# A change to a kernel

A Trainium2 kernel in raw Bass. Each change is traced through the code before it is run; then its result is given, and at the end why.

## The inputs

The reference program's inputs, by name, type and shape:

~~~text
L0_attn_a_x: float32 [4, 2048, 256]
L0_attn_a_W: float32 [256, 256]
L0_attn_a_b: float32 [256]
L0_attn_b_Wq: float32 [1024, 256]
L0_attn_b_bq: float32 [1024]
L0_attn_b_Wk: float32 [1024, 256]
L0_attn_b_bk: float32 [1024]
L0_attn_b_Wv: float32 [1024, 256]
L0_attn_b_bv: float32 [1024]
L0_attn_b_Wo: float32 [256, 1024]
L0_attn_b_bo: float32 [256]
L0_ffn_W_r: float32 [256, 256]
L0_ffn_W_k: float32 [256, 256]
L0_ffn_W_v: float32 [256, 256]
L0_ffn_mu_r: float32 [256]
L0_ffn_mu_k: float32 [256]
~~~

## The kernel

This version passes the check below. Parts that the changes do not touch are left out, as marked.

~~~python
from contextlib import ExitStack
import concourse.bass as bass
import numpy as np
from concourse import mybir
# ... lines 5 to 10 stand in the diff
P = 128
BATCH, SEQ, C = 4, 2048, 256
NBLK = BATCH * SEQ // P
BPB = SEQ // P
CK = C // P
EPS = 1e-5
HEADS, HD = 16, 64
QKV = HEADS * HD
GROUP = 4
NG = HEADS // GROUP
# ... lines 21 to 26 stand in the diff
    def __call__(self, sem, count):
        if not isinstance(count, int) or count > 0:
            self.eng.wait_ge(sem, count)
def identity(nc, pool, tile, made, n=1):
    nc.gpsimd.memset(tile[:, :], 0.0).then_inc(made, 1)
    pool.wait_ge(made, n)
    nc.gpsimd.affine_select(out=tile[:, :], in_=tile[:, :], compare_op=ALU.not_equal, fill=1.0,
                            base=0, pattern=[[-1, P]], channel_multiplier=1).then_inc(made, 1)
def ffn_constants(nc, stack):
    def sb(what, shape, dt=F32):
        return stack.enter_context(nc.sbuf_tensor(f"ffn_{what}", shape, dt))
    return (sb("w_h", [P, 3, CK, C], F32R), sb("w_l", [P, 3, CK, C], F32R), sb("mu", [P, 2, CK]), sb("ident", [P, P]))
def ffn_phase(nc, sems, name, x_in, x_out, tiles, weights=None, value=None):
# ... lines 40 to 47 left out
    def sem(what):
        return sems.enter_context(nc.semaphore(f"{name}_{what}"))
    with ExitStack() as mem:
        def sb(what, shape, dt=F32):
            return mem.enter_context(nc.sbuf_tensor(f"{name}_{what}", shape, dt))
        def bank(what):
            return mem.enter_context(nc.psum_tensor(f"{name}_{what}", [P, 2, 512], F32))
        x_raw = sb("x_raw", [P, 2, CB, C])
        x = sb("x", [P, SLOTS, CB, C])
        x_new = sb("x_new", [P, 2, CB, C])
        xn = sb("xn", [P, CB, C])
# ... lines 59 to 64 left out
        carrier = sb("carrier", [P, 1])
# ... lines 66 to 75 left out
        gate = sb("gate", [P, 2, 2 * C])
        gated = sb("gated", [P, 2, 2 * C])
        if weights is not None:
            w_raw = sb("w_raw", [P, 3, CK, C])
        w_h, w_l, mu, ident = tiles
# ... lines 81 to 89 left out
        w_high = sem("w_high")
        w_low = sem("w_low")
# ... lines 92 to 112 left out
        x_made = sem("x_made")
        if value is not None:
            value_wt, value_b = value
            wa = sb("wa", [P, CK, C])
            ba = sb("ba", [P, C])
            vb = sb("vb", [P, BATCH, C])
# ... lines 119 to 128 left out
            value_now = sb("value_now", [P, C])
            value_now_made = sem("value_now_made")
        def chunk(ap, c):
            return ap[:, bass.ts(c, CB), :]
# ... lines 133 to 145 left out
        def _(sp):
            need = Need(sp)
            if value is not None:
# ... lines 149 to 159 left out
            def batch(sp, b):
                for s in range(CPB):
                    c = b * CPB + s
                    if before(b, s):
                        sp.wait_ge(x_made, c)
# ... lines 165 to 169 left out
            sp.wait_ge(x_made, CHUNKS)
# ... lines 171 to 174 left out
        def _(pool):
# ... lines 176 to 179 left out
            if weights is not None:
                identity(nc, pool, ident, ident_made, 3)
            pool.wait_ge(ident_made, 2)
            def inverse_std(n, made):
                nc.gpsimd.tensor_tensor(veps[:, :], mv[:, :, 1], eps[:, :], ALU.add).then_inc(veps_made, 1)
                pool.wait_ge(veps_made, n)
                nc.gpsimd.tensor_tensor(rstd[:, :], veps[:, :], power[:, :], ALU.pow).then_inc(made, 1)
            first = 1 if value is not None else 0
            if value is not None:
                pool.wait_ge(va_mv, 1)
                inverse_std(1, va_rstd)
            def next_value(b):
                if value is not None:
                    nc.gpsimd.tensor_copy(value_now[:, :], vb[:, b, :]).then_inc(value_now_made, 1)
            def take(b, slot, loads):
                if value is None:
                    return
                pool.wait_ge(load[slot % 2], 16 * loads)
                pool.wait_ge(value_now_made, b + 1)
                row = value_now[:, :].unsqueeze(1).broadcast_to([P, CB, C])
                nc.gpsimd.tensor_tensor(x[:, slot, :, :], x_raw[:, slot % 2, :, :], row,
                                        ALU.add).then_inc(valued, 1)
# ... lines 202 to 205 left out
            def step_of(c, s):
                pool.wait_ge(xt_made, c + 1)
                need(mix_made, 2 * c)
                for k in range(CK):
                    nc.gpsimd.tensor_tensor(step[:, k, :], xt[:, s % 2, k, 1:N + 1], xt[:, s % 2, k, 0:N],
                                            ALU.subtract).then_inc(step_made, 1)
            if value is not None:
# ... lines 213 to 220 left out
            def add_gated(c, s):
                need(stored[s % 2], 16 * (c // 2) if isinstance(c, int) else 8 * (c - s % 2))
                for h in range(2):
                    pool.wait_ge(gated_made, 2 * c + h + 1)
                    flat = lambda tile: tile.rearrange("p (h a) c -> p h (a c)", h=2)[:, h]
                    last = nc.gpsimd.tensor_tensor(flat(x_new[:, s % 2, :, :]), flat(x[:, s % SLOTS, :, :]),
                                                   gated[:, h, :], ALU.add)
                last.then_inc(x_made, 1)
            def batch(pool, b):
                for s in range(CPB):
# ... lines 231 to 235 left out
                    if remain(b, s, 3) and s == 1 and value is not None:
# ... lines 237 to 239 left out
                    if remain(b, s, 3):
                        ahead = b + (s + 3) // CPB
                        if s == 1 and value is not None:
                            next_value(ahead)
                        if value is not None:
                            need(x_made, c)
# ... lines 246 to 249 left out
        def _(dve):
            need = Need(dve)
            def moments(src, n, made):
                for j in range(CB):
                    last = nc.vector.bn_stats(stats[:, j, :], src[:, j, :])
                last.then_inc(stats_made, 1)
                dve.wait_ge(stats_made, n)
                nc.vector.memset(carrier[:, :], 0.0)
# ... lines 258 to 260 left out
            def normalize(src, made):
                for j in range(CB):
                    last = nc.vector.tensor_scalar(xn[:, j, :], src[:, j, :], mv[:, j, 0:1], rstd[:, j:j + 1],
                                                   ALU.subtract, ALU.mult)
                last.then_inc(made, 1)
            first = 1 if value is not None else 0
            if value is not None:
# ... lines 268 to 271 left out
            if weights is not None:
                dve.wait_ge(consts, 16 * 5)
                dve.wait_ge(w_high, 1)
                nc.vector.tensor_tensor(w_l[:, :, :, :], w_raw[:, :, :, :], w_h[:, :, :, :].bitcast(F32),
                                        ALU.subtract).then_inc(w_low, 1)
            if value is not None:
                for b in range(BATCH):
                    dve.wait_ge(va_done, b + 1)
                    nc.vector.tensor_tensor(vb[:, b, :], (k_ps, v_ps)[b // 2][:, b % 2, 0:C],
                                            ba[:, :], ALU.add).then_inc(vb_made, 1)
            def moments_of(c, slot):
# ... lines 283 to 285 left out
                moments(x[:, slot, :, :], c + 1 + first, mv_made)
            def normalize_of(c, slot):
                dve.wait_ge(rstd_made, c + 1)
                need(t_done, c)
                if value is not None:
                    dve.wait_ge(va_t, BATCH)
                normalize(x[:, slot, :, :], xn_made)
            def mix_of(c, s):
                need(mixh_made, 2 * c)
                need(mixl_made, 2 * c)
                for k in range(CK):
                    dve.wait_ge(step_made, CK * c + k + 1)
                    for m in (K, R):
                        last = nc.vector.scalar_tensor_tensor(
                            mix[:, m, k, :], step[:, k, :], mu[:, m, k:k + 1], xt[:, s % 2, k, 0:N],
                            ALU.mult, ALU.add)
                        if k == CK - 1:
                            last.then_inc(mix_made, 1)
            def mix_low(c, n):
# ... lines 305 to 307 left out
                nc.vector.tensor_tensor(mix_l[:, m, :, :], mix[:, m, :, :], mix_h[:, m, :, :].bitcast(F32),
                                        ALU.subtract).then_inc(mixl_made, 1)
# ... lines 310 to 316 left out
            def act_low(c):
                for m in range(CK):
                    dve.wait_ge(acth_made, CK * c + m + 1)
                    need(v_done, 2 * c)
                    nc.vector.tensor_tensor(act_l[:, m, :], act[:, m, :], act_h[:, m, :].bitcast(F32),
                                            ALU.subtract).then_inc(actl_made, 1)
            def gate_value(c):
                need(x_made, c)
                for h in range(2):
                    dve.wait_ge(gate_made, 2 * c + h + 1)
                    dve.wait_ge(v_done, 2 * c + h + 1)
                    nc.vector.tensor_tensor(gated[:, h, :], v_ps[:, h, :], gate[:, h, :],
                                            ALU.mult).then_inc(gated_made, 1)
# ... lines 330 to 348 left out
        def _(act_e):
            need = Need(act_e)
            if value is not None:
                act_e.dma_start(wa[:, :, :], value_wt.rearrange("(k p) c -> p k c", p=P)).then_inc(wa_in, 16)
                act_e.dma_start(ba[:, :], value_b.partition_broadcast(P)).then_inc(wa_in, 16)
            if weights is not None:
# ... lines 355 to 360 left out
                nc.scalar.activation(w_h[:, :, :, :], w_raw[:, :, :, :], ACT.Copy).then_inc(w_high, 1)
            if value is not None:
                act_e.wait_ge(va_t, BATCH)
                for b in range(BATCH):
                    nc.scalar.activation(mix[:, b // 2, :, (b % 2) * P:(b % 2 + 1) * P],
                                         t_ps[:, :, b * P:(b + 1) * P], ACT.Copy).then_inc(va_xt, 1)
            def transposed(c, s):
# ... lines 368 to 375 left out
                nc.scalar.activation(xt[:, s % 2, :, 0:1], before, ACT.Copy)
                nc.scalar.activation(xt[:, s % 2, :, 1:N + 1], t_ps[:, :, :], ACT.Copy).then_inc(xt_made, 1)
            def mix_high(c, n):
# ... lines 379 to 381 left out
                nc.scalar.activation(mix_h[:, m, :, :], mix[:, m, :, :], ACT.Copy).then_inc(mixh_made, 1)
            def act_high(c, m):
                act_e.wait_ge(act_made, CK * c + m + 1)
                need(v_done, 2 * c)
                nc.scalar.activation(act_h[:, m, :], act[:, m, :], ACT.Copy).then_inc(acth_made, 1)
            def take(slot, loads):
                act_e.wait_ge(load[slot % 2], 16 * loads)
                nc.scalar.activation(x[:, slot, :, :], x_raw[:, slot % 2, :, :], ACT.Copy).then_inc(valued, 1)
            if value is None:
# ... lines 391 to 396 left out
            def batch(act_e, b):
                for s in range(CPB):
# ... lines 399 to 420 left out
                    if value is None and remain(b, s, 3):
                        ahead = b + (s + 3) // CPB
                        need(x_made, c)
# ... lines 424 to 426 left out
        def _(pe):
            need = Need(pe)
            w_parts = (w_h, w_l)
            if weights is not None:
                pe.wait_ge(ident_made, 4)
            if value is not None:
# ... lines 433 to 440 left out
                for b in range(BATCH):
                    for k in range(CK):
                        last = nc.tensor.matmul((k_ps, v_ps)[b // 2][:, b % 2, 0:C],
# ... lines 444 to 455 left out
            if weights is not None:
                pe.wait_ge(w_low, 1)
            def values(c):
                pe.wait_ge(actl_made, CK * (c + 1))
                for h in range(2):
                    need(gated_made, 2 * (c - 1) + h + 1)
                    if value is not None and isinstance(c, int) and c == 0:
                        pe.wait_ge(vb_made, BATCH)
                    for j in range(2):
                        t = (2 * h + j) * P
                        for n, (wp, xp) in enumerate(TERMS):
                            for k in range(CK):
                                last = nc.tensor.matmul(
                                    v_ps[:, h, j * C:(j + 1) * C],
# ... lines 470 to 472 left out
            def batch(pe, b):
                for s in range(CPB):
# ... lines 475 to 490 left out
                    for h in range(2):
                        need(gate_made, 2 * (c - 1) + h + 1)
                        for j in range(2):
                            t = (2 * h + j) * P
                            for n, (wp, xp) in enumerate(TERMS):
                                for k in range(CK):
                                    last = nc.tensor.matmul(
                                        r_ps[:, h, j * C:(j + 1) * C],
# ... lines 499 to 503 left out
def attention_phase(nc, sems, x_in, x_out, wq_t, wk_t, wv, wo_t, bq, bk, bv, bo, cos, sin, sin_neg):
    AHEAD = 2
    WCOLS = 8
    VE = HD + 1
    HI, LO = 0, 1
    TERMS = ((HI, HI), (HI, LO), (LO, HI))
    QC, KC, VC = 0, QKV, 2 * QKV
    def sem(what):
        return sems.enter_context(nc.semaphore(f"at_{what}"))
    with ExitStack() as mem:
        def sb(what, shape, dt=F32):
# ... lines 515 to 524 stand in the diff
        nsin_sb = sb("nsin", [P, BPB, HD // 2])
        bias = sb("bias", [P, 2 * QKV])
        bv_cols = sb("bv_cols", [P, WCOLS])
        out_bias = sb("out_bias", [P, C])
# ... lines 529 to 534 stand in the diff
        x_ln = sb("x_ln", [P, 2, C])
        x_res = sb("x_res", [P, 2, C])
        stats = sb("stats", [P, 6])
        mv = sb("mv", [P, 2])
        veps = sb("veps", [P, 1])
        power = sb("power", [P, 1])
        eps = sb("eps", [P, 1])
        carrier = sb("carrier", [P, 2])
# ... lines 543 to 550 stand in the diff
        k_rope = sb("k_rope", [P, 2, 512])
        q_rope = sb("q_rope", [P, 2, 512])
        qt_h = sb("qt_h", [P, WCOLS, P], F32R)
        qt_l = sb("qt_l", [P, WCOLS, P], F32R)
        kt_h = sb("kt_h", [P, WCOLS, 2, P], F32R)
        kt_l = sb("kt_l", [P, WCOLS, 2, P], F32R)
        v_h = sb("v_h", [P, 2, HEADS, VE], F16)
# ... lines 558 to 572 stand in the diff
        tb = [pb(f"tb{n}", [P, 512]) for n in range(3)]
        tab_in = sem("tab_in")
        raw_in = [sem("raw_in0"), sem("raw_in1")]
        made = sem("made")
# ... lines 577 to 582 stand in the diff
        wo_scaled = sem("wo_scaled")
        bv_made = sem("bv_made")
        ob_done = sem("ob_done")
        out_bias_made = sem("out_bias_made")
        res_biased = sem("res_biased")
        wt_done = sem("wt_done")
        wt_high = sem("wt_high")
        wt_low = sem("wt_low")
# ... lines 591 to 614 left out
        kt_low = sem("kt_low")
        qt_high = sem("qt_high")
        qt_low = sem("qt_low")
        vp_done = sem("vp_done")
        v_high = sem("v_high")
# ... lines 620 to 626 stand in the diff
        pt_low = sem("pt_low")
        pv_done = sem("pv_done")
        inv_made = sem("inv_made")
        ctx_made = sem("ctx_made")
        tc_done = sem("tc_done")
# ... lines 632 to 634 left out
        x_made = sem("x_made")
# ... lines 636 to 638 left out
        LOW = {"pt": pt_low, "tc": ct_low, "tk": kt_low, "tq": qt_low, "tx": xt_low}
# ... lines 640 to 644 left out
        def low_count(what, i, n):
            return {"pt": 2 * NG * i + n + 1, "tc": 2 * (i - 1) + n + 1, "tk": 2 * (i + 1) + n + 1,
# ... lines 647 to 649 left out
        def wait_turn(pe, what, n, i):
            at = TURNS.index((what, n)) - 3
            step = i
            while True:
                if at < 0:
                    at, step = at + len(TURNS), step - 1
                if isinstance(step, int) and step < 0:
                    pe.wait_ge(qt_low, 2)
# ... lines 658 to 677 left out
        def _(sp):
# ... lines 679 to 681 left out
            def weights(n, ap):
                need(w_free, n - 1)
                sp.dma_start(raw[:, n % 2, :].rearrange("p (a b) -> p a b", a=ap.shape[0] // P),
                             ap.rearrange("(k p) c -> p k c", p=P)).then_inc(raw_in[n % 2], 16)
            weights(0, wk_t)
            weights(1, wq_t)
            tables = [(cos_sb[:, :, :], cos), (sin_sb[:, :, :], sin), (nsin_sb[:, :, :], sin_neg),
                      (bv_cols[:, :], bv), (out_bias[:, :], bo.partition_broadcast(P)),
                      (bias[:, 0:QKV], bq.partition_broadcast(P)), (bias[:, QKV:], bk.partition_broadcast(P))]
            for dst, src in tables:
                sp.dma_start(dst, src).then_inc(tab_in, 16)
            weights(2, wv)
            weights(3, wo_t)
            def pair(sp, j):
                for s in range(2):
# ... lines 697 to 701 left out
                    sp.dma_start(x_res[:, s, :], x_in[:, i, :]).then_inc(res_in[s], 16)
                    if exists(j, s - 1):
                        sp.wait_ge(x_made, i)
                        sp.dma_start(x_out[:, i - 1, :], x_res[:, 1 - s, :]).then_inc(stored[1 - s], 16)
            over_pairs(pair)(sp)
            sp.wait_ge(x_made, NBLK)
            sp.dma_start(x_out[:, NBLK - 1, :], x_res[:, 1, :]).then_inc(stored[1], 16)
# ... lines 709 to 711 left out
        def _(pool):
            need = Need(pool)
            def inverse_std(t):
                pool.wait_ge(mv_made, t + 1)
                need(xn_made, t)
                nc.gpsimd.tensor_tensor(veps[:, :], mv[:, 1:2], eps[:, :], ALU.add).then_inc(veps_made, 1)
# ... lines 718 to 721 left out
            nc.gpsimd.memset(masks[:, :, :], 0.0).then_inc(made, 1)
            identity(nc, pool, ident, made, 2)
            inverse_std(0)
            past = dict(compare_op=ALU.is_ge, fill=MASKED, base=0, pattern=[[1, P]], channel_multiplier=-1)
            own = dict(compare_op=ALU.is_ge, fill=MASKED, base=0, pattern=[[-1, P]], channel_multiplier=1)
            nc.gpsimd.memset(masks[:, 0, P:2 * P], MASKED).then_inc(made, 1)
            for m, half, kind in ((0, 0, own), (1, 0, own), (1, 1, past), (2, 0, past), (2, 1, own)):
                part = masks[:, m, half * P:(half + 1) * P]
                nc.gpsimd.affine_select(out=part, in_=part, **kind).then_inc(made, 1)
            nc.gpsimd.memset(kt_h[:, :, 1, :].bitcast(F32), 0.0).then_inc(made, 1)
# ... lines 732 to 736 left out
            nc.gpsimd.tensor_copy(mask_even[:, :], masks[:, 0, :]).then_inc(made, 1)
            def rope(f, ch, n, kind):
                biased_by, by, rope_sb, roped, transposed = kind
                is_q = int(rope_sb is q_rope)
                nth = 4 * f + 2 * is_q + ch + 1
                if not is_q:
                    pool.wait_ge(k_copied, 2 * f + ch + 1)
                    nc.gpsimd.tensor_tensor(proj[:, ch, :], proj[:, ch, :],
                                            bias[:, QKV + ch * 512:QKV + ch * 512 + 512], ALU.add).then_inc(k_biased, 1)
                pool.wait_ge(biased_by, 2 * f + ch + 1)
                nc.gpsimd.tensor_tensor(pool_carrier[:, :], eps[:, :], eps[:, :], ALU.add)
                part = lambda tile: tile[:, ch, :].rearrange("p (h d) -> p h d", d=HD // 2)
                nc.gpsimd.tensor_tensor(part(by_cos), part(proj), cos_sb[:, n, :].unsqueeze(1).broadcast_to(
                    [P, 16, HD // 2]), ALU.mult).then_inc(cos_made, 1)
                pool.wait_ge(cos_made, nth)
                pool.wait_ge(by, 2 * f + ch + 1)
                need(transposed, 2 * (f - 1) + ch + 1)
                nc.gpsimd.tensor_tensor(rope_sb[:, ch, :], by_cos[:, ch, :], by_sin[:, ch, :],
# ... lines 755 to 768 stand in the diff
                    if exists(j, s + 2):
                        inverse_std(i + 2)
                    pool.wait_ge(res_in[s], count(j, s))
                    pool.wait_ge(out_bias_made, 1)
                    nc.gpsimd.tensor_tensor(x_res[:, s, :], x_res[:, s, :], out_bias[:, :],
                                            ALU.add).then_inc(res_biased, 1)
                    if exists(j, s + 1):
                        for ch in range(2):
                            rope(i + 1, ch, (i + 1) % BPB, queries)
                    if exists(j, s + 2):
                        for ch in range(2):
                            rope(i + 2, ch, (i + 2) % BPB, keys)
            over_pairs(pair)(pool)
        @block.vector
        def _(dve):
            need = Need(dve)
            def moments(t, slot, loaded):
                dve.wait_ge(ln_in[slot], loaded)
                nc.vector.bn_stats(stats[:, :], x_ln[:, slot, :]).then_inc(stats_made, 1)
                dve.wait_ge(stats_made, t + 1)
                need(rstd_made, t)
                nc.vector.memset(carrier[:, 0:1], 0.0)
                nc.vector.bn_aggr(mv[:, :], stats[:, :]).then_inc(mv_made, 1)
            def normalize(t, slot):
                dve.wait_ge(rstd_made, t + 1)
# ... lines 794 to 801 stand in the diff
                low(xt_l[:, slot, :, :], bank[:, 0:C].rearrange("p (k t) -> p k t", k=CK),
                    xt_h[:, slot, :, :], xt_low)
            def sines(f, ch, n, biased, by):
                dve.wait_ge(biased, 2 * f + ch + 1)
                halves = proj[:, ch, :].rearrange("p (h e d) -> p e h d", e=2, d=HD // 2)
                out = by_sin[:, ch, :].rearrange("p (h e d) -> p e h d", e=2, d=HD // 2)
                for e, table in enumerate((nsin_sb, sin_sb)):
                    t = table[:, n, :].unsqueeze(1).broadcast_to([P, 8, HD // 2])
                    last = nc.vector.tensor_tensor(out[:, e], halves[:, 1 - e], t, ALU.mult)
# ... lines 811 to 815 left out
            def query_bias(f, ch):
                if isinstance(f, int) and f == 0:
                    dve.wait_ge(tab_in, 16 * 7)
                dve.wait_ge(q_done, 2 * f + ch + 1)
                dve.wait_ge(k_roped, 2 * f + ch + 1)
                nc.vector.tensor_tensor(proj[:, ch, :], pr_ps[:, ch, :], bias[:, ch * 512:ch * 512 + 512],
                                        ALU.add).then_inc(q_biased, 1)
# ... lines 823 to 852 stand in the diff
            dve.wait_ge(raw_in[0], 32)
            wv_raw = raw[:, 0, :].rearrange("p (a c) -> p a c", a=WCOLS)
            nc.vector.tensor_reduce(wsum[:, :], wv_raw, AX.X, ALU.add,
                                    apply_absolute_value=True).then_inc(v_chain, 1)
            dve.wait_ge(v_chain, 1)
            nc.vector.tensor_scalar(v_down[:, :], wsum[:, :], float(np.sqrt(C)) / V_TOP, 1e-30, ALU.mult,
                                    ALU.max).then_inc(v_chain, 1)
            dve.wait_ge(v_chain, 2)
            nc.vector.reciprocal(v_up[:, :], v_down[:, :]).then_inc(v_chain, 1)
            key_sines(0, 1, 0)
            dve.wait_ge(v_chain, 3)
            for a in range(WCOLS):
                last = nc.vector.tensor_scalar(wv_raw[:, a, :], wv_raw[:, a, :], v_up[:, a:a + 1], None, ALU.mult)
# ... lines 866 to 871 left out
            nc.vector.tensor_copy(bv_wide[:, :, :], bv_cols[:, :].unsqueeze(2).broadcast_to([P, WCOLS, P]))\
# ... lines 873 to 878 left out
            nc.vector.tensor_tensor(out_bias[:, :], c_ps[:, 0:C], out_bias[:, :], ALU.add).then_inc(out_bias_made, 1)
            qt_low_of(0, 1, tb[0])
            for n in range(2, 4):
                wv_low(n)
            wo_raw = raw[:, 1, :].rearrange("p (a c) -> p a c", a=WCOLS)
# ... lines 884 to 889 stand in the diff
                need(p_made, NG * bi + g - 1)
                nc.vector.memset(carrier[:, 1:2], 0.0)
# ... lines 892 to 913 stand in the diff
                    front, ahead = exists(j, s + 1), exists(j, s + 2)
                    def context(bi, g):
                        dve.wait_ge(pv_done, NG * bi + g + 1)
                        src = c_ps[:, 0:GROUP * VE].rearrange("p (h d) -> p h d", d=VE)
                        nc.vector.reciprocal(inv[:, :, :], src[:, :, HD:VE]).then_inc(inv_made, 1)
                        dve.wait_ge(inv_made, NG * bi + g + 1)
                        nc.vector.tensor_tensor(
                            ctx[:, g * GROUP * HD:(g + 1) * GROUP * HD].rearrange("p (h d) -> p h d", d=HD),
                            src[:, :, 0:HD], inv[:, :, :].broadcast_to([P, GROUP, HD]),
                            ALU.mult).then_inc(ctx_made, 1)
                    def pt_low_of(g):
                        for half in range(2):
# ... lines 926 to 932 stand in the diff
                    if front:
                        key_sines(i + 1, 1, (i + 1) % BPB)
                    if exists(j, s - 1):
                        context(i - 1, NG - 1)
                    for ch in range(2):
                        dve.wait_ge(v_high, 2 * i + ch + 1)
                        nc.vector.tensor_tensor(v_l[:, s, 8 * ch:8 * ch + 8, :],
                                                pr_ps[:, ch, :].rearrange("p (h d) -> p h d", d=HD),
                                                v_h[:, s, 8 * ch:8 * ch + 8, 0:HD], ALU.subtract).then_inc(v_low, 1)
# ... lines 942 to 953 left out
                        query_sines(i + 1, 0, (i + 1) % BPB)
                    tops(i, s, 3)
                    pt_low_of(1)
                    if ahead:
                        xt_low_of(i + 2, s, turn_bank("tx", 0))
# ... lines 959 to 966 stand in the diff
                        query_bias(i + 1, 1)
                        query_sines(i + 1, 1, (i + 1) % BPB)
                    context(i, 1)
                    pt_low_of(2)
                    if front:
                        if s == 1:
                            sel = ((j + 1) % (BPB // 2) + BPB // 2 - 1) // (BPB // 2)
                            nc.vector.tensor_copy(mask_even[:, :], masks[:, sel, :]).then_inc(mask_made, 1)
# ... lines 975 to 983 left out
            dve.wait_ge(pv_done, NG * NBLK)
            src = c_ps[:, 0:GROUP * VE].rearrange("p (h d) -> p h d", d=VE)
            nc.vector.reciprocal(inv[:, :, :], src[:, :, HD:VE]).then_inc(inv_made, 1)
            dve.wait_ge(inv_made, NG * NBLK)
            nc.vector.tensor_tensor(ctx[:, 3 * GROUP * HD:QKV].rearrange("p (h d) -> p h d", d=HD),
                                    src[:, :, 0:HD], inv[:, :, :].broadcast_to([P, GROUP, HD]),
                                    ALU.mult).then_inc(ctx_made, 1)
            for b in range(2):
# ... lines 992 to 998 stand in the diff
                nc.scalar.activation(out, in_, ACT.Copy).then_inc(sem_, 1)
            def xt_high_of(t, slot, bank):
                act.wait_ge(tx_done, t + 1)
                copy(xt_h[:, slot, :, :], bank[:, 0:C].rearrange("p (k t) -> p k t", k=CK), xt_high)
            def kt_high_of(f, b, slot, bank):
                act.wait_ge(tk_done, 2 * f + b + 1)
                copy(kt_h[:, 4 * b:4 * b + 4, slot, :], bank[:, :].rearrange("p (k t) -> p k t", k=4), kt_high)
            def qt_high_of(f, b, bank):
                act.wait_ge(tq_done, 2 * f + b + 1)
                copy(qt_h[:, 4 * b:4 * b + 4, :], bank[:, :].rearrange("p (k t) -> p k t", k=4), qt_high)
            def keys_copy(f, ch):
                act.wait_ge(k_done, 2 * f + ch + 1)
                Need(act)(q_roped, 2 * (f - 1) + ch + 1)
# ... lines 1012 to 1018 stand in the diff
                copy(w_h[:, k, VC + half * 512:VC + half * 512 + 512], s_ps[:, n % 2, :], wt_high)
            weights_high(0, KC)
            xt_high_of(0, 0, tb[0])
            weights_high(1, QC)
            xt_high_of(1, 1, tb[1])
# ... lines 1024 to 1026 left out
                kt_high_of(0, b, 0, tb[b])
            for n in range(2):
                wv_high(n)
            for b in range(2):
                qt_high_of(0, b, tb[(b + 2) % 3])
# ... lines 1032 to 1048 stand in the diff
                    front, ahead = exists(j, s + 1), exists(j, s + 2)
                    def pt_high_of(g):
                        for half in range(2):
                            n = 2 * g + half
                            act.wait_ge(pt_done, 2 * NG * i + n + 1)
                            copy(pt_h[:, g % 2, half, :], turn_bank("pt", n)[:, :], pt_high)
                    exps(i, 1)
                    for ch in range(2):
                        act.wait_ge(vp_done, 2 * i + ch + 1)
                        Need(act)(pv_done, NG * i if exists(j, s - 1) else 0)
                        copy(v_h[:, s, 8 * ch:8 * ch + 8, 0:HD],
                             pr_ps[:, ch, :].rearrange("p (h d) -> p h d", d=HD), v_high)
                    pt_high_of(0)
                    if exists(j, s - 1):
                        for b in range(2):
                            act.wait_ge(tc_done, 2 * (i - 1) + b + 1)
                            copy(ct_h[:, 4 * b:4 * b + 4, :],
# ... lines 1066 to 1086 left out
            for b in range(2):
                act.wait_ge(tc_done, 2 * (NBLK - 1) + b + 1)
                copy(ct_h[:, 4 * b:4 * b + 4, :], turn_bank("tc", b)[:, :].rearrange("p (k t) -> p k t", k=4),
                     ct_high)
        @block.tensor
        def _(pe):
            need = Need(pe)
            w = (w_h, w_l)
            wo = (wo_h, wo_l)
            xt = (xt_h, xt_l)
# ... lines 1097 to 1101 left out
            def project(slot, ch, col, done):
                for n, (xp, wp) in enumerate(TERMS):
                    for k in range(CK):
                        last = nc.tensor.matmul(pr_ps[:, ch, :], xt[xp][:, slot, k, :], w[wp][:, k, col:col + 512],
# ... lines 1106 to 1108 left out
            def key(f, ch, slot):
                need(q_biased, 2 * (f - 1) + ch + 1)
                project(slot, ch, KC + ch * 512, k_done)
            def query(ch, slot, read, read_count):
                pe.wait_ge(read, read_count + ch + 1)
                project(slot, ch, QC + ch * 512, q_done)
# ... lines 1115 to 1119 left out
            def transpose_rope(f, b, src, roped, bank, done):
                pe.wait_ge(roped, 2 * f + b + 1)
                for a in range(4):
                    last = nc.tensor.transpose(bank[:, a * P:(a + 1) * P], src[:, b, a * P:(a + 1) * P], ident[:, :])
                last.then_inc(done, 1)
# ... lines 1125 to 1131 stand in the diff
                        last = nc.tensor.matmul(c_ps[:, 0:C], (ct_h, ct_l)[xp][:, a, :], wo[wp][:, a, :],
                                                start=n == 0 and a == 0, stop=n == 2 and a == WCOLS - 1)
                last.then_inc(wo_done, 1)
            def values_product(g):
                for h in range(GROUP):
                    head = g * GROUP + h
                    out = c_ps[:, h * VE:h * VE + VE]
                    for slot in range(2):
                        ph = pt_h[:, g % 2, h // 2, ((h % 2) * 2 + slot) * P:((h % 2) * 2 + slot + 1) * P]
                        pl = pt_l[:, g % 2, h // 2, ((h % 2) * 2 + slot) * P:((h % 2) * 2 + slot + 1) * P]
                        nc.tensor.matmul(out, ph, v_h[:, slot, head, :], start=slot == 0, stop=False)
                        nc.tensor.matmul(out[:, 0:HD], ph, v_l[:, slot, head, :], start=False, stop=False)
                        last = nc.tensor.matmul(out, pl, v_h[:, slot, head, :], start=False, stop=slot == 1)
# ... lines 1145 to 1148 left out
            def wv_transposes(n):
                pe.wait_ge(v_scaled, 1)
                k, half = divmod(n, 2)
                need(wt_low, n - 1)
                for a in range(4):
                    o = 4 * half + a
                    last = nc.tensor.transpose(s_ps[:, n % 2, a * P:(a + 1) * P],
                                               raw[:, 0, o * C + k * P:o * C + (k + 1) * P], ident[:, :])
# ... lines 1157 to 1171 left out
            pe.wait_ge(raw_in[1], 32)
            for a in range(WCOLS):
                last = nc.tensor.matmul(c_ps[:, 0:C], bv_wide[:, a, :],
                                        raw[:, 1, a * C:(a + 1) * C], start=a == 0, stop=a == WCOLS - 1)
            last.then_inc(ob_done, 1)
            pe.wait_ge(kt_low, 1)
# ... lines 1178 to 1182 left out
            pe.wait_ge(wt_low, 4)
            def scores(bi, g):
                pe.wait_ge(qt_low, 2 * bi + g // 2 + 1)
                pe.wait_ge(kt_low, 2 * bi + g // 2 + 1)
                need(top_made, NG * bi + g)
                for a in range(2):
                    for n, (qp, kp) in enumerate(TERMS):
                        for e in range(2):
                            rows = slice(e * HD, (e + 1) * HD)
                            last = nc.tensor.matmul(
                                s_ps[:, e, a * 2 * P:(a + 1) * 2 * P],
                                (qt_h, qt_l)[qp][rows, 2 * g + a, :],
                                (kt_h, kt_l)[kp][rows, 2 * g + a, :, :].rearrange("p s t -> p (s t)"),
# ... lines 1196 to 1198 left out
            def pair(pe, j):
                for s in range(2):
                    i = 2 * j + s
                    front, ahead = exists(j, s + 1), exists(j, s + 2)
                    def transpose_prob(g):
                        pe.wait_ge(p_made, NG * i + g + 1)
                        for half in range(2):
                            wait_turn(pe, "pt", 2 * g + half, i)
                            bank = turn_bank("pt", 2 * g + half)
                            for a in range(4):
                                h, slot = 2 * half + a // 2, a % 2
                                last = nc.tensor.transpose(bank[:, a * P:(a + 1) * P],
                                                           prob[:, g % 2, h, slot * P:(slot + 1) * P], ident[:, :])
# ... lines 1212 to 1219 left out
                    if exists(j, s - 1):
                        pe.wait_ge(pt_low, 2 * NG * i)
                        pe.wait_ge(ctx_made, NG * i - 1)
                        values_product(NG - 1)
                    transpose_prob(0)
                    scores(i, 2)
                    if exists(j, s - 1):
                        pe.wait_ge(ctx_made, NG * i)
# ... lines 1228 to 1234 left out
                    pe.wait_ge(pt_low, 2 * NG * i + 2)
# ... lines 1236 to 1241 left out
                    pe.wait_ge(ctx_made, NG * i + 1)
# ... lines 1243 to 1249 left out
                    pe.wait_ge(pt_low, 2 * NG * i + 4)
                    if exists(j, s - 1):
                        pe.wait_ge(x_made, i)
# ... lines 1253 to 1265 left out
                    pe.wait_ge(pt_low, 2 * NG * i + 6)
                    pe.wait_ge(ctx_made, NG * i + 2)
# ... lines 1268 to 1270 left out
            pe.wait_ge(pt_low, 2 * NG * NBLK)
            pe.wait_ge(ctx_made, NG * NBLK - 1)
            values_product(NG - 1)
            pe.wait_ge(ctx_made, NG * NBLK)
# ... lines 1275 to 1278 left out
def build(nc, x, wa_t, ba, wq_t, bq, wk_t, bk, wv, bv, wo_t, bo, wr_t, wkk_t, wvv_t, mu_r, mu_k, cos, sin, sin_neg,
          out):
    x1 = nc.dram_tensor("x_after_ffn", (P, NBLK, C), F32, kind="Internal").ap()
    x2 = nc.dram_tensor("x_after_attention", (P, NBLK, C), F32, kind="Internal").ap()
# ... lines 1283 to 1292 left out
def kernel(**inputs):
# ... lines 1294 to 1300 left out
    arrays = {
        "x": lay(a["L0_attn_a_x"].reshape(NBLK, P, C).transpose(1, 0, 2)),
# ... lines 1303 to 1305 left out
        "wv": lay(a["L0_attn_b_Wv"]), "bv": lay(a["L0_attn_b_bv"].reshape(QKV // P, P).T),
# ... lines 1307 to 1314 left out
    out = nc.dram_tensor("out_x", (P, NBLK, C), _mybir.dt.float32, kind="ExternalOutput").ap()
# ... lines 1316 to 1318 left out
    return lay(got.transpose(1, 0, 2)).reshape(BATCH, SEQ, C)
~~~

## The check

Each version is built for the chip and then run in the instruction-level simulator with its race detector on. The run must end, and the outputs must be finite and agree with the reference within bounds. A version can fail by a data race, a semaphore race, a deadlock, NaN or inf, wrong values, a read of memory that it has not written, or a refusal by the build. The simulator fills memory that was never written with NaN and refuses most reads of bytes that still belong to an earlier tile.

## Change 1, to the kernel above

~~~diff
--- before.py
+++ after.py
@@ -5,6 +5,7 @@
 F32 = mybir.dt.float32
 F32R = mybir.dt.float32r
 F16 = mybir.dt.float16
+U32 = mybir.dt.uint32
 ALU = mybir.AluOpType
 ACT = mybir.ActivationFunctionType
 AX = mybir.AxisListType
@@ -21,6 +22,10 @@
 SCALE = 1.0 / float(np.sqrt(HD))
 MASKED = -1e30
 V_TOP = 2.0**14
+W_TOP = 2.0**10
+S_LEAST = 2.0**-10
+O_LEAST = 2.0**-60
+EXPONENT = 0x7F800000
 class Need:
     def __init__(self, eng):
         self.eng = eng
@@ -515,10 +520,10 @@
             return mem.enter_context(nc.sbuf_tensor(f"at_{what}", shape, dt))
         def pb(what, shape):
             return mem.enter_context(nc.psum_tensor(f"at_{what}", shape, F32))
-        w_h = sb("w_h", [P, CK, 3 * QKV], F32R)
-        w_l = sb("w_l", [P, CK, 3 * QKV], F32R)
-        wo_h = sb("wo_h", [P, WCOLS, C], F32R)
-        wo_l = sb("wo_l", [P, WCOLS, C], F32R)
+        w_h = sb("w_h", [P, CK, 3 * QKV], F16)
+        w_l = sb("w_l", [P, CK, 3 * QKV], F16)
+        wo_h = sb("wo_h", [P, WCOLS, C], F16)
+        wo_l = sb("wo_l", [P, WCOLS, C], F16)
         raw = sb("raw", [P, 2, CK * QKV])
         cos_sb = sb("cos", [P, BPB, HD // 2])
         sin_sb = sb("sin", [P, BPB, HD // 2])
@@ -529,6 +534,12 @@
         wsum = sb("wsum", [P, WCOLS])
         v_down = sb("v_down", [P, WCOLS])
         v_up = sb("v_up", [P, WCOLS])
+        w_max = sb("w_max", [P, 3])
+        w_top = sb("w_top", [P, 3])
+        w_pow = sb("w_pow", [P, 3])
+        w_up = sb("w_up", [P, 3])
+        o_down = sb("o_down", [P, 1])
+        s_scale = sb("s_scale", [P, 1])
         masks = sb("masks", [P, 3, 2 * P])
         mask_even = sb("mask_even", [P, 2 * P])
         ident = sb("ident", [P, P])
@@ -543,8 +554,8 @@
         pool_carrier = sb("pool_carrier", [P, 1])
         rstd = sb("rstd", [P, 1])
         xn = sb("xn", [P, C])
-        xt_h = sb("xt_h", [P, 2, CK, P], F32R)
-        xt_l = sb("xt_l", [P, 2, CK, P], F32R)
+        xt_h = sb("xt_h", [P, 2, CK, P], F16)
+        xt_l = sb("xt_l", [P, 2, CK, P], F16)
         proj = sb("proj", [P, 2, 512])
         by_cos = sb("by_cos", [P, 2, 512])
         by_sin = sb("by_sin", [P, 2, 512])
@@ -558,15 +569,14 @@
         v_l = sb("v_l", [P, 2, HEADS, HD], F16)
         masked = sb("masked", [P, 2, GROUP, 2 * P])
         top = sb("top", [P, 2, GROUP])
-        shift = sb("shift", [P, 2, GROUP])
         prob = sb("prob", [P, 2, GROUP, 2 * P])
         bv_wide = prob[:, 0, :, :].rearrange("p a (b c) -> p (a b) c", b=2)
         pt_h = sb("pt_h", [P, 2, 2, 512], F16)
         pt_l = sb("pt_l", [P, 2, 2, 512], F16)
         inv = sb("inv", [P, GROUP, 1])
         ctx = raw[:, 1, 0:QKV]
-        ct_h = sb("ct_h", [P, WCOLS, P], F32R)
-        ct_l = sb("ct_l", [P, WCOLS, P], F32R)
+        ct_h = sb("ct_h", [P, WCOLS, P], F16)
+        ct_l = sb("ct_l", [P, WCOLS, P], F16)
         s_ps = pb("s_ps", [P, 2, 512])
         pr_ps = pb("pr_ps", [P, 2, 512])
         c_ps = pb("c_ps", [P, 512])
@@ -577,6 +587,11 @@
         w_high = sem("w_high")
         w_low = sem("w_low")
         w_free = sem("w_free")
+        w_maxed = sem("w_maxed")
+        w_topped = sem("w_topped")
+        w_chain = sem("w_chain")
+        w_upped = sem("w_upped")
+        bias_scaled = sem("bias_scaled")
         v_bound = sem("v_bound")
         v_chain = sem("v_chain")
         v_scaled = sem("v_scaled")
@@ -620,7 +635,6 @@
         v_low = sem("v_low")
         s_done = sem("s_done")
         top_made = sem("top_made")
-        shift_made = sem("shift_made")
         p_made = sem("p_made")
         pt_done = sem("pt_done")
         pt_high = sem("pt_high")
@@ -755,14 +769,22 @@
                                         ALU.add).then_inc(roped, 1)
             keys = (k_biased, k_by, k_rope, k_roped, tk_done)
             queries = (q_biased, q_by, q_rope, q_roped, tq_done)
+            def weights_top(n):
+                pool.wait_ge(w_maxed, n + 1)
+                nc.gpsimd.partition_all_reduce(w_top[:, n:n + 1], w_max[:, n:n + 1], P,
+                                               bass.bass_isa.ReduceOp.max).then_inc(w_topped, 1)
+            weights_top(0)
             inverse_std(1)
+            weights_top(1)
             pool.wait_ge(tab_in, 16 * 7)
+            pool.wait_ge(bias_scaled, 1)
             for ch in range(2):
                 rope(0, ch, 0, keys)
             for ch in range(2):
                 rope(0, ch, 0, queries)
-            for ch in range(2):
-                rope(1, ch, 1, keys)
+            rope(1, 0, 1, keys)
+            weights_top(2)
+            rope(1, 1, 1, keys)
             def pair(pool, j):
                 for s in range(2):
                     i = 2 * j + s
@@ -794,8 +816,8 @@
                 need(tx_done, t)
                 nc.vector.tensor_scalar(xn[:, :], x_ln[:, slot, :], mv[:, 0:1], rstd[:, :],
                                         ALU.subtract, ALU.mult).then_inc(xn_made, 1)
-            def low(out, src, high, sem_, dt=F32):
-                high = high.bitcast(F32) if dt is F32 else high
+            def low(out, src, high, sem_, dt=F16):
+                high = high.bitcast(F32) if dt is F32R else high
                 nc.vector.tensor_tensor(out, src, high, ALU.subtract).then_inc(sem_, 1)
             def xt_low_of(t, slot, bank):
                 dve.wait_ge(xt_high, t + 1)
@@ -823,30 +845,61 @@
             def kt_low_of(f, b, slot, bank):
                 dve.wait_ge(kt_high, 2 * f + b + 1)
                 low(kt_l[:, 4 * b:4 * b + 4, slot, :], bank[:, :].rearrange("p (k t) -> p k t", k=4),
-                    kt_h[:, 4 * b:4 * b + 4, slot, :], kt_low)
+                    kt_h[:, 4 * b:4 * b + 4, slot, :], kt_low, F32R)
             def qt_low_of(f, b, bank):
                 dve.wait_ge(qt_high, 2 * f + b + 1)
                 low(qt_l[:, 4 * b:4 * b + 4, :], bank[:, :].rearrange("p (k t) -> p k t", k=4),
-                    qt_h[:, 4 * b:4 * b + 4, :], qt_low)
+                    qt_h[:, 4 * b:4 * b + 4, :], qt_low, F32R)
+            def weights_scale(n):
+                if n == 2:
+                    dve.wait_ge(wo_scaled, 1)
+                else:
+                    dve.wait_ge(raw_in[n], 16)
+                nc.vector.tensor_reduce(w_max[:, n:n + 1], raw[:, min(n, 1), :], AX.X, ALU.max,
+                                        apply_absolute_value=True).then_inc(w_maxed, 1)
+            def weights_power(n):
+                dve.wait_ge(w_topped, n + 1)
+                nc.vector.tensor_scalar(w_pow[:, n:n + 1].bitcast(U32), w_top[:, n:n + 1].bitcast(U32),
+                                        EXPONENT, None, ALU.bitwise_and).then_inc(w_chain, 1)
+                dve.wait_ge(w_chain, 3 * n + 1)
+                nc.vector.tensor_scalar(w_pow[:, n:n + 1], w_pow[:, n:n + 1], O_LEAST if n == 2 else S_LEAST, 1.0 / W_TOP, ALU.max,
+                                        ALU.mult).then_inc(w_chain, 1)
+                dve.wait_ge(w_chain, 3 * n + 2)
+                nc.vector.reciprocal(w_up[:, n:n + 1], w_pow[:, n:n + 1]).then_inc(w_chain, 1)
+                dve.wait_ge(w_chain, 3 * n + 3)
+                nc.vector.memset(carrier[:, 0:1], 0.0).then_inc(w_upped, 1)
             def weights_low(n, col):
                 dve.wait_ge(w_high, n + 1)
                 for k in range(CK):
-                    last = nc.vector.tensor_tensor(
-                        w_l[:, k, col:col + QKV], raw[:, n, k * QKV:(k + 1) * QKV],
-                        w_h[:, k, col:col + QKV].bitcast(F32), ALU.subtract)
+                    last = nc.vector.scalar_tensor_tensor(
+                        w_l[:, k, col:col + QKV], raw[:, n, k * QKV:(k + 1) * QKV], w_up[:, n:n + 1],
+                        w_h[:, k, col:col + QKV], ALU.mult, ALU.subtract)
                 last.then_inc(w_free, 1)
+            def scales_of_scores():
+                dve.wait_ge(tab_in, 16 * 7)
+                nc.vector.tensor_scalar(bias[:, 0:QKV], bias[:, 0:QKV], w_up[:, 1:2], None, ALU.mult)
+                nc.vector.tensor_scalar(bias[:, QKV:], bias[:, QKV:], w_up[:, 0:1], None,
+                                        ALU.mult).then_inc(bias_scaled, 1)
+                nc.vector.scalar_tensor_tensor(s_scale[:, :], w_pow[:, 0:1], -SCALE, w_pow[:, 1:2],
+                                               ALU.mult, ALU.mult).then_inc(bias_scaled, 1)
+                dve.wait_ge(bias_scaled, 2)
             def wv_low(n):
                 dve.wait_ge(wt_high, n + 1)
                 k, half = divmod(n, 2)
                 cols = VC + half * 512
                 nc.vector.tensor_tensor(w_l[:, k, cols:cols + 512], (s_ps[:, 0, :], s_ps[:, 1, :])[n % 2],
-                                        w_h[:, k, cols:cols + 512].bitcast(F32), ALU.subtract).then_inc(wt_low, 1)
+                                        w_h[:, k, cols:cols + 512], ALU.subtract).then_inc(wt_low, 1)
             moments(0, 0, 16)
             normalize(0, 0)
+            weights_scale(0)
             moments(1, 1, 16)
+            weights_scale(1)
+            weights_power(0)
             weights_low(0, KC)
             xt_low_of(0, 0, tb[0])
             normalize(1, 1)
+            weights_power(1)
+            scales_of_scores()
             weights_low(1, QC)
             xt_low_of(1, 1, tb[1])
             key_sines(0, 0, 0)
@@ -884,6 +937,7 @@
             for a in range(WCOLS):
                 last = nc.vector.tensor_scalar(wo_raw[:, a, :], wo_raw[:, a, :], v_down[:, a:a + 1], None, ALU.mult)
             last.then_inc(wo_scaled, 1)
+            weights_scale(2)
             key_sines(1, 0, 1)
             def tops(bi, odd, g):
                 dve.wait_ge(s_done, NG * bi + g + 1)
@@ -892,22 +946,22 @@
                 for h in range(GROUP):
                     last = nc.vector.tensor_tensor_reduce(
                         out=masked[:, g % 2, h, :], in0=s_ps[:, h % 2, (h // 2) * 2 * P:(h // 2 + 1) * 2 * P],
-                        in1=masks[:, 2, :] if odd else mask_even[:, :], scale=1.0, scalar=-3e38,
-                        op0=ALU.add, op1=ALU.max, accum_out=top[:, g % 2, h:h + 1])
+                        in1=masks[:, 2, :] if odd else mask_even[:, :], scale=s_scale[:, :], scalar=3e38,
+                        op0=ALU.add, op1=ALU.min, accum_out=top[:, g % 2, h:h + 1])
                 last.then_inc(top_made, 1)
-                dve.wait_ge(top_made, NG * bi + g + 1)
-                nc.vector.tensor_scalar(shift[:, g % 2, :], top[:, g % 2, :], -SCALE, None,
-                                        ALU.mult).then_inc(shift_made, 1)
             def ct_low_of(bi, b):
                 dve.wait_ge(ct_high, 2 * bi + b + 1)
                 low(ct_l[:, 4 * b:4 * b + 4, :], turn_bank("tc", b)[:, :].rearrange("p (k t) -> p k t", k=4),
                     ct_h[:, 4 * b:4 * b + 4, :], ct_low)
             dve.wait_ge(made, MADE)
             tops(0, False, 0)
+            weights_power(2)
+            nc.vector.tensor_copy(o_down[:, :], w_pow[:, 2:3]).then_inc(w_low, 1)
             dve.wait_ge(w_high, 3)
-            nc.vector.tensor_tensor(wo_l[:, :, :], wo_raw, wo_h[:, :, :].bitcast(F32),
-                                    ALU.subtract).then_inc(w_low, 1)
-            dve.wait_ge(w_low, 1)
+            nc.vector.scalar_tensor_tensor(wo_l[:, :, :].rearrange("p a c -> p (a c)"), raw[:, 1, :], w_up[:, 2:3],
+                                           wo_h[:, :, :].rearrange("p a c -> p (a c)"),
+                                           ALU.mult, ALU.subtract).then_inc(w_low, 1)
+            dve.wait_ge(w_low, 2)
             def pair(dve, j):
                 for s in range(2):
                     i = 2 * j + s
@@ -926,7 +980,7 @@
                             n = 2 * g + half
                             dve.wait_ge(pt_high, 2 * NG * i + n + 1)
                             low(pt_l[:, g % 2, half, :], turn_bank("pt", n)[:, :], pt_h[:, g % 2, half, :],
-                                pt_low, F16)
+                                pt_low)
                     tops(i, s, 1)
                     if ahead:
                         moments(i + 2, s, count(j, s + 2))
@@ -959,8 +1013,8 @@
                     if exists(j, s - 1):
                         dve.wait_ge(wo_done, i)
                         dve.wait_ge(res_biased, i)
-                        nc.vector.tensor_tensor(x_res[:, 1 - s, :], c_ps[:, 0:C], x_res[:, 1 - s, :],
-                                                ALU.add).then_inc(x_made, 1)
+                        nc.vector.scalar_tensor_tensor(x_res[:, 1 - s, :], c_ps[:, 0:C], o_down[:, :],
+                                                       x_res[:, 1 - s, :], ALU.mult, ALU.add).then_inc(x_made, 1)
                     if front:
                         kt_low_of(i + 1, 0, 1 - s, turn_bank("tk", 0))
                         qt_low_of(i + 1, 0, turn_bank("tq", 0))
@@ -992,7 +1046,8 @@
                 ct_low_of(NBLK - 1, b)
             dve.wait_ge(wo_done, NBLK)
             dve.wait_ge(res_biased, NBLK)
-            nc.vector.tensor_tensor(x_res[:, 1, :], c_ps[:, 0:C], x_res[:, 1, :], ALU.add).then_inc(x_made, 1)
+            nc.vector.scalar_tensor_tensor(x_res[:, 1, :], c_ps[:, 0:C], o_down[:, :], x_res[:, 1, :],
+                                           ALU.mult, ALU.add).then_inc(x_made, 1)
         @block.scalar
         def _(act):
             def copy(out, in_, sem_):
@@ -1012,7 +1067,9 @@
                 copy(proj[:, ch, :], pr_ps[:, ch, :], k_copied)
             def weights_high(n, col):
                 act.wait_ge(raw_in[n], 16)
-                copy(w_h[:, :, col:col + QKV], raw[:, n, :].rearrange("p (k c) -> p k c", k=CK), w_high)
+                act.wait_ge(w_upped, n + 1)
+                nc.scalar.activation(w_h[:, :, col:col + QKV], raw[:, n, :].rearrange("p (k c) -> p k c", k=CK),
+                                     ACT.Copy, scale=w_up[:, n:n + 1]).then_inc(w_high, 1)
             def wv_high(n):
                 act.wait_ge(wt_done, n + 1)
                 k, half = divmod(n, 2)
@@ -1032,17 +1089,19 @@
             for n in range(2, 4):
                 wv_high(n)
             keys_copy(1, 0)
-            act.wait_ge(wo_scaled, 1)
-            copy(wo_h[:, :, :], raw[:, 1, :].rearrange("p (a c) -> p a c", a=WCOLS), w_high)
             keys_copy(1, 1)
             def exps(bi, g):
-                act.wait_ge(shift_made, NG * bi + g + 1)
+                act.wait_ge(top_made, NG * bi + g + 1)
                 Need(act)(pt_done, 2 * (NG * bi + g - 1))
                 for h in range(GROUP):
                     last = nc.scalar.activation(prob[:, g % 2, h, :], masked[:, g % 2, h, :], ACT.Exp,
-                                                bias=shift[:, g % 2, h:h + 1], scale=SCALE)
+                                                bias=top[:, g % 2, h:h + 1], scale=-1.0)
                 last.then_inc(p_made, 1)
             exps(0, 0)
+            act.wait_ge(wo_scaled, 1)
+            act.wait_ge(w_upped, 3)
+            nc.scalar.activation(wo_h[:, :, :], raw[:, 1, :].rearrange("p (a c) -> p a c", a=WCOLS), ACT.Copy,
+                                 scale=w_up[:, 2:3]).then_inc(w_high, 1)
             def pair(act, j):
                 for s in range(2):
                     i = 2 * j + s
@@ -1125,7 +1184,7 @@
             def output(bi):
                 pe.wait_ge(ct_low, 2 * (bi + 1))
                 if isinstance(bi, int) and bi == 0:
-                    pe.wait_ge(w_low, 1)
+                    pe.wait_ge(w_low, 2)
                     pe.wait_ge(out_bias_made, 1)
                 for n, (xp, wp) in enumerate(TERMS):
                     for a in range(WCOLS):
~~~

### Trace

1. The hunks in order:
   - U32 and four constants.
   - w_h, w_l, wo_h, wo_l become F16.
   - New w_max, w_top, w_pow, w_up [P,3]; o_down, s_scale [P,1].
   - xt_h/l and ct_h/l become F16; `shift` is removed.
   - Five new semaphores; shift_made is removed.
   - Pool: weights_top(0..2), a wait on bias_scaled.
   - `low` bitcasts only for F32R; kt and qt pass F32R.
   - DVE: weights_scale, weights_power, rescaled weights_low, scales_of_scores, wv_low without bitcast, a new prologue order.
   - tops: `scale=s_scale`, min; wo_l rescaled, w_low counts 2; o_down in both residual adds.
   - ACT: scaled weight copies, exps on top_made with scale -1, wo copy moved after exps(0,0).
   - PE: output waits w_low 2.

2. Dtypes. Projections multiply xt by w, both F16 now; the output multiplies ct by wo, both F16. Scores keep F32R on both sides. `low` defaults to F16, so xt, ct and pt are not bitcast, and kt and qt are. Every line that bitcast w_h or wo_h changes with the tiles. No mixed pair appears in the printed lines.

3. Early deadlock? DVE: moments(0), normalize(0,0), which needs rstd 1 from Pool's `inverse_std(0)`, issued before `weights_top(0)`. Then weights_scale(0) raises w_maxed to 1 and Pool raises w_topped to 1. `inverse_std(1)` needs mv_made 2, from moments(1), which needs rstd 1 and the load of its x_ln slot. DVE weights_scale(1) gives w_maxed 2. weights_power(0) waits w_topped 1 and gives w_upped 1. ACT weights_high(0) gives w_high 1. DVE weights_low(0) and xt_low_of follow, the latter on ACT's xt_high 1. normalize(1) uses inverse_std(1); weights_power(1) waits w_topped 2, given after it. ACT weights_high(1) then has w_upped 2. No cycle.

4. w_chain values: `3 * n + 1..3` gives 1,2,3, then 4,5,6, then 7,8,9; three increments per call match. Each in-place step on w_pow and the reciprocal follows a wait on its producer, which the Trainium skill's VectorE page names as a cure for a stale same-engine read-after-write. The final wait on 3n+3 precedes the carrier memset that raises w_upped, so w_up has been written before ACT and the later DVE instructions read it.

5. raw slot 0 reuse: weights(2) needs w_free 1, raised by weights_low(0). weights_scale(0) precedes that on DVE, and ACT's read precedes w_high 1. Slot 1 likewise, through w_free 2. Both max reads happen before the slots can be reloaded.

6. Bias scaling. DVE waits tab_in 112, scales bias[:,0:QKV] by w_up[:,1] and the other half by w_up[:,0]. weights(0) is wk and weights(1) is wq, and bias holds bq first, so the indices match. The second tensor_scalar raises bias_scaled to 1, s_scale raises it to 2. Pool's wait of 1 covers the k half, the only half it reads. DVE waits 2 before query_bias. Both increments come from one queue, and the first one meets Pool's wait.

7. Does the negative scale invert the mask? MASKED stays -1e30, and s_scale = -SCALE·pow0·pow1. If the scale applied to in0 alone, masked entries would be the minimum and exp would choose them. The call passes `scale` beside op0=add and op1=min; the Trainium skill does not state the order. The floor decides plausibly: `S_LEAST` bounds pow at 2^-20, so the scale's magnitude is at least 2^-43, about 1.1e-13, and 1e30 times that is still about 1e17. Such a floor serves (in0+in1)·scale, giving +1e17 or more for masked entries. Then top = -max and exp(-masked+top) = exp(SCALE·s-max), masked entries 0. The init 3e38 suits min. The sign closes under that reading.

8. Magnitudes. w_pow = 2^e/1024 and w_up = 1024/2^e, so scaled weights stay below 2048 in fp16, and their low parts are under 1. The mask 0x7F800000 keeps only the exponent, and DVE raw-bit mode passes raw patterns. x is layer-normed. ctx is bounded by the V_TOP scaling, 2^14, under 65504. The high and low parts together hold about 22 bits.

9. wo. DVE raises wo_scaled, then weights_scale(2) waits it and reads raw[:,1,:], 2048 elements. weights_power(2) comes after tops(0,0). Pool reaches weights_top(2) after `rope(1, 0, 1, keys)`, which needs key_sines(1,0,1); DVE issues that before tops. Only rope(1,1) needs DVE's pair body, and it comes later. ACT: keys_copy(1,0) and (1,1), exps(0,0) on top_made 1, then w_upped 3, wo copy, w_high 3. DVE waits w_high 3 after weights_power(2). No cycle.

10. Aliases around the moved copy. ctx is raw[:,1,0:QKV]; DVE writes it only in the pair loop, after w_low 2, which follows w_high 3 and wo_l, so both wo reads are finished. bv_wide lies in prob[:,0], which exps(0,0) writes. The removed wo_scaled wait before it did order PE's bv matmul; now top_made 1 does, since tops follows the out_bias add from c_ps and wo_scaled on DVE.

11. w_low: the o_down copy makes 1, wo_l makes 2; DVE and PE wait 2. o_down reads w_pow after w_chain 9. The residual is c_ps·o_down + x_res, while x_res carries the unscaled out_bias: correct algebra. It runs on DVE with one PSUM tensor input, as the skill's PSUM page allows.

12. top now feeds ACT directly. tops(bi,g) waits p_made NG·bi+g-1, so exps(g-2), which read masked and top of that slot, is finished. At g=2 that is p_made 1. exps waits NG·bi+g+1 on top_made, raised by the last of four reduces. The removed DVE self-wait served only shift.

13. Operand legality. The Trainium skill's ScalarE page allows scale as a per-partition pointer, covering the ACT copies. partition_all_reduce works on [P,1] SBUF columns, and GPSIMD is the engine for cross-partition reduction. A pointer `scale` in tensor_tensor_reduce is neither confirmed nor refused. SBUF use shrinks with the F16 tiles.

14. Weighing: no order fault found. The riskiest new access is exps(0,0) writing prob over bv_wide, closed by `act.wait_ge(top_made, NG * bi + g + 1)`. Remaining doubt rests on tensor_tensor_reduce's scale order and pointer form. The forecast is a pass.

Verdict before the run: it passes the check (chance of passing: 76 in 100).

### Result

The version passed the check. It also gave the right result on a Trainium2 chip.

## Why change 1 passed

A near version deadlocked:

~~~text
DeadlockException: Deadlock detected!
simulate(): machine quiescent with 55 timeline(s) still parked — deadlock:
  core 0 I-2708: parked on SemWait { wait: SyncWait { sync_type: semaphore, id: 210, ant_name: Some("at_x_made"), wait_mode: sem_ge_imm, wait_value: Some(1), wait_reg: None }, receive_overhead_ns: 0 }
  core 0 I-2868: parked on SemWait { wait: SyncWait { sync_type: semaphore, id: 184, ant_name: Some("at_k_by"), wait_mode: sem_ge_imm, wait_value: Some(4), wait_reg: None }, receive_overhead_ns: 8 }
[cut]
~~~

From that version to this one:

~~~diff
--- before.py
+++ after.py
@@ -21,5 +21,5 @@
 NG = HEADS // GROUP
 SCALE = 1.0 / float(np.sqrt(HD))
-MASKED = 1e30
+MASKED = -1e30
 V_TOP = 2.0**14
 W_TOP = 2.0**10
@@ -783,7 +783,7 @@
             for ch in range(2):
                 rope(0, ch, 0, queries)
-            for ch in range(2):
-                rope(1, ch, 1, keys)
+            rope(1, 0, 1, keys)
             weights_top(2)
+            rope(1, 1, 1, keys)
             def pair(pool, j):
                 for s in range(2):
~~~

The weakest place is where Pool computes the third weight maximum. DVE's `weights_power(2)` waits for `w_topped` 3, which only `weights_top(2)` raises, and DVE runs it before the pair body. Pool's `rope(1, 1, 1, keys)` waits on `k_by` for 2·1 + 1 + 1 = 4. That count comes from `key_sines(i + 1, 1, (i + 1) % BPB)`, inside DVE's pair body at i = 0.

With `weights_top(2)` after both ropes, Pool waits for DVE's pair body while DVE waits for Pool. The near version's message matches: one instruction is parked on `at_k_by` at wait value 4. The one parked on `at_x_made` 1 is likely downstream, since the first residual add lies in the pair loop; the other 53 parked timelines are not printed here.

This version puts `weights_top(2)` between the two ropes. `rope(1, 0, 1, keys)` needs only `k_by` 3, from `key_sines(1, 0, 1)`, which DVE issues before `tops(0, False, 0)`. So Pool reaches the reduction, `w_topped` reaches 3, DVE enters the pair body, and `k_by` 4 follows.

The rule comes from the code: each engine takes its queue in order, so a producer must not stand behind a wait that its own consumer satisfies only after receiving that producer's result.

The trace in hindsight. The forecast was right. Step 9 decided it: Pool reaches `weights_top(2)` after `rope(1, 0, 1, keys)`, and only `rope(1,1)` needs DVE's pair body. Step 14 named a different access as riskiest.

Step 10 is false in "DVE writes it only in the pair loop": the last block's `ctx[:, 3 * GROUP * HD:QKV]` is written after the loop. That write is also after `w_low` 2, so the conclusion stands. The same step's ordering of the bias matmul rests partly on left-out lines.

The pass settles steps 7 and 13: the build takes the pointer `scale`, and it acts on the sum. On `in0` alone, `ALU.min` would have chosen the masked entries at -1e30 and the values would be wrong.

To carry over. When a cross-engine reduction is inserted into a prologue, check that no earlier wait on its queue needs work which the consumer issues only after receiving that reduction's result.
